# A change to a kernel

A Trainium2 kernel in Tile for eight cores. Each change is traced through the code before it is run; then its result is given, and at the end why.

## The inputs

From the reference program:

~~~python
kernel_name = 'mk_seq_preln_d1_jaxref_r8_fae5c9'
_drawn_inputs = setup_float32
def setup_float32(seed: int=0):
    np.random.seed(seed)
    _w = jnp.asarray
    def _L0_attn_setup():
        import math
        import jax, jax.numpy as jnp
        import numpy as np
        B, T, D = (2, 256, 256)
        H = 16
        HD = D // H
        key = jax.random.key(0)
        k1, k2, k3 = jax.random.split(key, 3)
        x = jax.random.normal(k1, (B, T, D), dtype=jnp.float32)
        w_attn = jax.random.normal(k2, (D, 3 * D), dtype=jnp.float32) * (1.0 / math.sqrt(D))
        w_proj = jax.random.normal(k3, (D, D), dtype=jnp.float32) * (1.0 / math.sqrt(D))
        return {'x': x, 'w_attn': w_attn, 'w_proj': w_proj}
    _L0_attn_in = _L0_attn_setup()
    def _L0_ffn_setup():
        import jax, jax.numpy as jnp
        import numpy as np
        from jax import lax
        H = 256
        I = 128
        E = 32
        K = 4
        SH_I = 256
        EPS = 1e-06
        def _rmsnorm(x, w, eps=EPS):
            var = jnp.mean(jnp.square(x.astype(jnp.float32)), axis=-1, keepdims=True)
            return (x * lax.rsqrt(var + eps)).astype(x.dtype) * w
        key = jax.random.key(0)
        ks = jax.random.split(key, 8)
        s = lambda d: 1.0 / np.sqrt(d)
        return {'x': jax.random.normal(ks[0], (2, 256, H), jnp.float32), 'norm_w': jnp.ones((H,), jnp.float32), 'router_w': jax.random.normal(ks[1], (E, H), jnp.float32) * s(H), 'w1': jax.random.normal(ks[2], (E, H, 2 * I), jnp.float32) * s(H), 'w2': jax.random.normal(ks[3], (E, I, H), jnp.float32) * s(I), 'sg': jax.random.normal(ks[4], (H, SH_I), jnp.float32) * s(H), 'su': jax.random.normal(ks[5], (H, SH_I), jnp.float32) * s(H), 'sd': jax.random.normal(ks[6], (SH_I, H), jnp.float32) * s(SH_I)}
    _L0_ffn_in = _L0_ffn_setup()
    _d = {'L0_attn_x': _L0_attn_in['x'], 'L0_attn_w_attn': _L0_attn_in['w_attn'], 'L0_attn_w_proj': _L0_attn_in['w_proj'], 'L0_ffn_norm_w': _L0_ffn_in['norm_w'], 'L0_ffn_router_w': _L0_ffn_in['router_w'], 'L0_ffn_w1': _L0_ffn_in['w1'], 'L0_ffn_w2': _L0_ffn_in['w2'], 'L0_ffn_sg': _L0_ffn_in['sg'], 'L0_ffn_su': _L0_ffn_in['su'], 'L0_ffn_sd': _L0_ffn_in['sd']}
    _x0 = _d['L0_attn_x']
    _d['L0_attn_x'] = jax.random.normal(jax.random.fold_in(jax.random.key(0), 1), (1, 1024, 256), dtype=_x0.dtype)
    del _x0
    return _d
def setup_float32(seed=0):
    import zlib
    import numpy as np
    out = dict(_drawn_inputs(seed))
    spreads = {'L0_ffn_norm_w': (1.0, 0.2)}
    factors = {}
    for name, (base, spread) in spreads.items():
        noise = np.random.default_rng([zlib.crc32(name.encode()), seed]).standard_normal(out[name].shape)
        drawn = base * np.exp(spread * noise) if base else spread * noise
        out[name] = jnp.asarray(drawn.astype(out[name].dtype))
    for name, factor in factors.items():
        out[name] = (out[name] * factor).astype(out[name].dtype)
    return out
def setup_inputs():
    return {k: jnp.asarray(v).astype(jnp.bfloat16) for k, v in setup_float32(0).items()}
~~~

## The kernel

This version passes the check below.

~~~python
from concourse import mybir
import concourse.bass as bass
ACT = mybir.ActivationFunctionType
ALU = mybir.AluOpType
BF = mybir.dt.bfloat16
F32 = mybir.dt.float32
G8 = [list(range(8))]
E = 32
def input_shard_spec():
    return {"L0_attn_x": (None, ("core_a", "core_b", "hbm"), None)}
def kernel(tc, ins, outs):
    nc = tc.nc
    x, wat, wpr = ins["L0_attn_x"], ins["L0_attn_w_attn"], ins["L0_attn_w_proj"]
    out = outs[0]
    PE, DVE, POOL, SP = mybir.EngineType.PE, mybir.EngineType.DVE, mybir.EngineType.Pool, mybir.EngineType.SP
    ACTE = mybir.EngineType.Activation
    from contextlib import ExitStack
    with ExitStack() as es:
        cst = es.enter_context(tc.sbuf_pool(name="cst", bufs=1))
        wk = es.enter_context(tc.sbuf_pool(name="wk", bufs=1))
        rot = es.enter_context(tc.sbuf_pool(name="rot", bufs=3))
        pms = es.enter_context(tc.psum_pool(name="pms", bufs=1))
        pacc = es.enter_context(tc.psum_pool(name="pacc", bufs=1))
        es2 = es.enter_context(ExitStack())
        pbig = es2.enter_context(tc.psum_pool(name="pbig", bufs=2))
        es.enter_context(tc.manual_schedule(engines={PE, DVE, POOL, ACTE, SP}))
        xs = cst.tile([128, 256], BF, name="xs")
        nc.sync.dma_start(out=xs[:], in_=x[0])
        watt = cst.tile([128, 2, 768], BF, name="watt")
        nc.scalar.dma_start(out=watt[:], in_=wat[:, :].rearrange("(k p) c -> p k c", p=128))
        rws = cst.tile([E, 256], BF, name="rws")
        nc.sync.dma_start(out=rws[:], in_=ins["L0_ffn_router_w"][:, :])
        nw = cst.tile([128, 2], BF, name="nw")
        nc.sync.dma_start(out=nw[:], in_=ins["L0_ffn_norm_w"][:].rearrange("(k p) -> p k", p=128))
        wpro = cst.tile([128, 2, 256], BF, name="wpro")
        nc.sync.dma_start(out=wpro[:], in_=wpr[:, :].rearrange("(k p) c -> p k c", p=128))
        wd = []
        def wload(o, i, after=None):
            d = nc.sync.dma_start(out=o, in_=i)
            if after is None and len(wd) >= 10:
                after = wd[-4]
            if after is not None:
                tc.add_manual_dep(d.ins, after.ins.name, mybir.DependencyInfo(
                    mybir.DependencyClass.Sync, mybir.DependencyReason.DATA), reason="pace")
            wd.append(d)
        w1 = cst.tile([128, E + 2, 2, 256], BF, name="w1")
        w2 = cst.tile([128, E + 2, 256], BF, name="w2")
        sg = ins["L0_ffn_sg"][:, :].rearrange("(k p) (s c) -> p s k c", p=128, s=2)
        su = ins["L0_ffn_su"][:, :].rearrange("(k p) (s c) -> p s k c", p=128, s=2)
        for s in range(2):
            wload(w1[:, s, :, 0:128], sg[:, s])
            wload(w1[:, s, :, 128:256], su[:, s])
        w1v = ins["L0_ffn_w1"][:, :, :].rearrange("e (k p) c -> p e k c", p=128)
        w2v = ins["L0_ffn_w2"][:, :, :].rearrange("e p c -> p e c")
        wload(w1[:, 2:4], w1v[:, 0:2])
        wload(w2[:, 0:2, :], ins["L0_ffn_sd"][:, :].rearrange("(s p) c -> p s c", p=128))
        wsrc = cst.tile([128, 512], BF, name="wsrc")
        nc.vector.memset(wsrc[:], 0.0)
        wps = pacc.tile([128, 512], F32, name="wps", tag="macc")
        wpst = [wps]
        def warm_pe(n):
            for _ in range(n):
                nc.tensor.matmul(wpst[0][:, 0:256], wsrc[:, 0:128], wsrc[:, 0:256], start=True, stop=True)
        warm_pe(16)
        ident = cst.tile([128, 128], BF, name="ident")
        nc.gpsimd.memset(ident[:], 0.0)
        nc.gpsimd.affine_select(out=ident[:], in_=ident[:], pattern=[[-1, 128]], compare_op=ALU.not_equal,
                                fill=1.0, base=0, channel_multiplier=1)
        mhalf = cst.tile([128, 1], F32, name="mhalf")
        nc.gpsimd.memset(mhalf[:], -0.5)
        cmask = cst.tile([128, 128], BF, name="cmask")
        nc.gpsimd.memset(cmask[:], 3e38)
        nc.gpsimd.affine_select(out=cmask[:], in_=cmask[:], pattern=[[1, 128]], compare_op=ALU.is_ge,
                                fill=0.0, base=0, channel_multiplier=-1)
        hsel = cst.tile([128, 8], BF, name="hsel")
        nc.gpsimd.memset(hsel[:], 1.0)
        nc.gpsimd.affine_select(out=hsel[:], in_=hsel[:], pattern=[[-16, 8]], compare_op=ALU.is_ge,
                                fill=0.0, base=0, channel_multiplier=1)
        nc.gpsimd.affine_select(out=hsel[:], in_=hsel[:], pattern=[[16, 8]], compare_op=ALU.is_ge,
                                fill=0.0, base=15, channel_multiplier=-1)
        vaug = wk.tile([128, 8, 2, 17], BF, name="vaug")
        nc.vector.memset(vaug[:], 1.0)
        qka = wk.tile([64, 2, 8, 128], BF, name="qka")
        nc.vector.memset(qka[0:33, 1].bitcast(F32), 1.0019378662109375)
        nc.vector.memset(qka[0:33, 0], 0.0)
        warm = cst.tile([1, 1], F32, name="warm")
        nc.scalar.activation(warm[:], mhalf[0:1, :], ACT.Exp)
        def tile_on(sl, shape, dt, name):
            return wk.tile([128] + shape, dt, name=name)[sl]
        def ln_stats(src, sl, nm, mul=1.0, eps=1e-5):
            st = tile_on(sl, [6], F32, f"st{nm}")
            nc.vector.bn_stats(st, src)
            mv = tile_on(sl, [2], F32, f"mv{nm}")
            nc.vector.bn_aggr(mv, st)
            ve = tile_on(sl, [1], F32, f"ve{nm}")
            nc.vector.tensor_scalar(ve, mv[:, 1:2], mul, eps, ALU.mult, ALU.add)
            r = tile_on(sl, [1], F32, f"r{nm}")
            nc.gpsimd.tensor_tensor(r, ve, mhalf[sl, :], ALU.pow)
            return mv, r
        mv0, r0 = ln_stats(xs[:], slice(0, 128), "0")
        chunks = [(0, 4), (4, 8)]
        xrx = wk.tile([128, 256], BF, name="xrx")
        nrx = wk.tile([128, 8], BF, name="nrx")
        yr = [wk.tile([128, 2, 8, 16], BF, name=f"yr{ci}") for ci in range(2)]
        oc = [wk.tile([128, qb - qa, 256], BF, name=f"oc{ci}") for ci, (qa, qb) in enumerate(chunks)]
        cc = es.enter_context(tc.collective(
            replica_groups=G8, shared_outs=[qka[:], vaug[:], xrx[:], nrx[:]] + [t[:] for t in yr] + [t[:] for t in oc], sems=8))
        sqk, sv, sx, sy0, sy1, so0, so1, sf = cc.sems
        sy, so = (sy0, sy1), (so0, so1)
        inc = cc.remote_dma_broadcast_einops(xrx[:], xs[:], remote_sem=sx, rearrange="R (S i) d -> S (R i) d",
                                             sizes=dict(S=8))
        cc.wait_inc(sx, inc, acquire=[xrx[:]])
        xn = wk.tile([128, 256], BF, name="xn")
        nc.vector.tensor_scalar(xn[:], xs[:], mv0[:, 0:1], r0[:, 0:1], ALU.subtract, ALU.mult)
        xnT = wk.tile([128, 2, 128], BF, name="xnT")
        tp = pms.tile([128, 2, 128], BF, name="tp", tag="ms")
        for k in range(2):
            nc.tensor.transpose(tp[:, k, :], xn[:, k * 128:(k + 1) * 128], ident[:])
        nc.vector.tensor_copy(xnT[:], tp[:])
        qkp = [pbig.tile([128, 2, 128], F32, name=f"qkp{g}", tag="big") for g in range(2)]
        vp = pms.tile([128, 256], F32, name="vp", tag="gb")
        for g in range(2):
            for s in range(2):
                c0 = s * 256 + g * 128
                for k in range(2):
                    nc.tensor.matmul(qkp[g][:, s, :], watt[:, k, c0:c0 + 128], xnT[:, k, :], start=k == 0, stop=k == 1)
        for k in range(2):
            nc.tensor.matmul(vp[:], xnT[:, k, :], watt[:, k, 512:768], start=k == 0, stop=k == 1)
        qk = [wk.tile([128, 2, 128], BF, name=f"qk{g}") for g in range(2)]
        nc.vector.tensor_copy(qk[0][:], qkp[0][:])
        nc.scalar.copy(qk[1][:], qkp[1][:])
        vs = wk.tile([128, 256], BF, name="vs")
        evac = nc.vector.tensor_copy(vs[:], vp[:])
        wload(w1[:, 4:6], w1v[:, 2:4], after=evac)
        wload(w2[:, 2:4], w2v[:, 0:2])
        wload(w2[:, 4:6], w2v[:, 2:4])
        for b in range(4, E, 2):
            wload(w1[:, 2 + b:4 + b], w1v[:, b:b + 2])
            if b % 4 == 2:
                wload(w2[:, b:b + 4], w2v[:, b - 2:b + 2])
        inc = 0
        for g in range(2):
            inc += cc.remote_dma_broadcast_einops(qka[32 * g + 1:32 * g + 17], qk[g][:], remote_sem=sqk,
                                                  rearrange="R (S p) a t -> S p a R t")
        cc.wait_inc(sqk, inc, acquire=[qka[:]])
        inc = cc.remote_dma_broadcast_einops(vaug[:, :, :, 0:16], vs[:].rearrange("t (g s d) -> t g s d", g=2, s=8),
                                             remote_sem=sv, rearrange="R t g S d -> S t R g d")
        cc.wait_inc(sv, inc, acquire=[vaug[:]])
        nps = pms.tile([128, 2, 2, 8], F32, name="nps", tag="ms")
        sq = wk.tile([128, 2, 2, 128], BF, name="sq")
        for g in range(2):
            nc.vector.tensor_tensor(sq[:, g], qk[g][:], qk[g][:], ALU.mult)
            for a in range(2):
                nc.tensor.matmul(nps[:, g, a, :], sq[:, g, a, :], hsel[:], start=True, stop=True)
        nmax = wk.tile([128, 1], BF, name="nmax")
        nc.vector.tensor_reduce(nmax[:], nps[:], mybir.AxisListType.XYZ, ALU.max)
        inc = cc.remote_dma_broadcast_einops(nrx[:].rearrange("p (r f) -> p r f", f=1), nmax[:], remote_sem=sf,
                                             repeat="R p f -> S p R f")
        cc.wait_inc(sf, inc, acquire=[nrx[:]])
        rwT = cst.tile([128, 2, E], BF, name="rwT")
        tpr = pms.tile([128, 2, E], BF, name="tpr", tag="ms")
        for k in range(2):
            nc.tensor.transpose(tpr[:, k, :], rws[:, k * 128:(k + 1) * 128], ident[0:E, 0:E])
        nc.vector.tensor_copy(rwT[:], tpr[:])
        yps = {}
        sps, allpt, ran, exped, masked, summed = {}, {}, [], set(), set(), set()
        def scores(ci, kb):
            u = (ci, kb)
            qa, qb = chunks[ci]
            q0 = max(qa, kb)
            N = (qb - q0) * 128
            sp = sps[u] = pbig.tile([128, 2, 512], F32, name="sp", tag="big")
            for h in range(2):
                r = slice(32 * h, 32 * h + 17)
                nc.tensor.matmul(sp[:, h, 0:N], qka[r, 1, kb, :], qka[r, 0, q0:qb, :], start=True, stop=True)
            ran.append(u)
        def exps(ci, kb):
            u = (ci, kb)
            qa, qb = chunks[ci]
            N = (qb - max(qa, kb)) * 128
            if u not in allpt:
                allpt[u] = rot.tile([128, 2, 512], BF, name="pt", tag="pt", bufs=6)
            nc.scalar.activation(allpt[u][:, :, 0:N], sps[u][:, :, 0:N], ACT.Exp, scale=0.25)
            exped.add(u)
        def mask(ci, kb):
            u = (ci, kb)
            if kb >= chunks[ci][0]:
                nc.vector.tensor_tensor(allpt[u][:, :, 0:128], allpt[u][:, :, 0:128],
                                        cmask[:].unsqueeze(1).broadcast_to([128, 2, 128]), ALU.min)
            masked.add(u)
        def values(ci, kb):
            u = (ci, kb)
            qa, qb = chunks[ci]
            q0 = max(qa, kb)
            if ci not in yps:
                yps[ci] = pacc.tile([128, qb - qa, 2, 17], F32, name=f"yps{ci}", tag="yacc")
            for qt in range(q0, qb):
                for h in range(2):
                    nc.tensor.matmul(yps[ci][:, qt - qa, h, :], allpt[u][:, h, (qt - q0) * 128:(qt - q0 + 1) * 128],
                                     vaug[:, kb, h, :], start=kb == 0 and qt == qa and h == 0, stop=kb == qt,
                                     skip_group_check=True)
            summed.add(u)
        ys = {}
        def yout(ci):
            qa, qb = chunks[ci]
            nq = qb - qa
            rec = wk.tile([128, nq, 2, 1], F32, name=f"rec{ci}")
            nc.vector.reciprocal(rec[:], yps[ci][:, :, :, 16:17])
            y = ys[ci] = wk.tile([128, nq, 2, 16], BF, name=f"y{ci}")
            nc.vector.tensor_tensor(y[:], yps[ci][:, :, :, 0:16], rec[:].broadcast_to([128, nq, 2, 16]), ALU.mult)
        def ysend(ci):
            qa, qb = chunks[ci]
            y = ys[ci]
            inc = 0
            for g in range(2):
                inc += cc.remote_dma_broadcast_einops(yr[ci][16 * qa:16 * qb, g], y[:, :, g, :], remote_sem=sy[ci],
                                                      rearrange="R (S i) q d -> S (q i) R d", sizes=dict(S=8))
            cc.wait_inc(sy[ci], inc, acquire=[yr[ci][:]])
        def guard(step):
            if step == 3:
                red = gd["red"] = wk.tile([128, 1], BF, name="red")
                nc.vector.tensor_reduce(red[:], nrx[:], mybir.AxisListType.X, ALU.max)
            elif step == 4:
                rps = gd["rps"] = pms.tile([1, 128], F32, name="rps", tag="ms")
                nc.tensor.matmul(rps[:], gd["red"][:], ident[:], start=True, stop=True)
            elif step == 5:
                m1 = wk.tile([1, 1], F32, name="m1")
                nc.vector.tensor_reduce(m1[:], gd["rps"][:], mybir.AxisListType.X, ALU.max)
                fl = gd["fl"] = wk.tile([1, 1], mybir.dt.int32, name="fl")
                nc.vector.tensor_scalar(fl[:], m1[:], 280.0, None, ALU.is_gt)
            elif step == 6:
                gd["rv"] = nc.values_load(gd["fl"][:], engines=[PE, DVE, POOL, ACTE])
            else:
                with tc.If(gd["rv"] > 0):
                    shift()
                    for u in list(ran):
                        again(*u)
        def bank(h):
            return (pms if h == 0 else pacc).tile([128, 4, 128], F32, name=f"fb{h}", tag=("gb", "macc")[h])
        def shift():
            qmask = wk.tile([128, 128], F32, name="qmask")
            nc.gpsimd.memset(qmask[:], 3e38)
            nc.gpsimd.affine_select(out=qmask[:], in_=qmask[:], pattern=[[-1, 128]], compare_op=ALU.is_ge,
                                    fill=-1e30, base=0, channel_multiplier=1)
            mx = wk.tile([128, 2, 16], F32, name="mx")
            nc.gpsimd.memset(mx[:], -3e38)
            for h in range(2):
                r = slice(32 * h, 32 * h + 17)
                for qt in range(8):
                    for b in range(qt // 4 + 1):
                        sp = bank(b)
                        w = min(4, qt + 1 - 4 * b)
                        nc.tensor.matmul(sp[:, 0:w, :], qka[r, 0, qt, :], qka[r, 1, 4 * b:4 * b + w, :], start=True, stop=True)
                        if b == qt // 4:
                            nc.vector.tensor_tensor(sp[:, qt % 4, :], sp[:, qt % 4, :], qmask[:], ALU.min)
                        nc.vector.tensor_reduce(mx[:, b, 8 * h + qt:8 * h + qt + 1], sp[:, 0:w, :],
                                                mybir.AxisListType.XY, ALU.max)
            nc.vector.tensor_tensor(mx[:, 0], mx[:, 0], mx[:, 1], ALU.max)
            nmx = wk.tile([128, 16], BF, name="nmx")
            nc.vector.tensor_scalar(nmx[:], mx[:, 0], -1.0, None, ALU.mult)
            for h in range(2):
                for b in range(2):
                    sp = bank(b)
                    row = slice(32 * h, 32 * h + 1)
                    for t in range(4):
                        c = 8 * h + 4 * b + t
                        nc.tensor.matmul(sp[row, t, :], nmx[:, c:c + 1], ident[:], start=True, stop=True)
                    nc.vector.tensor_copy(qka[row, 0, 4 * b:4 * b + 4, :], sp[row])
        def again(ci, kb):
            u = (ci, kb)
            qa, qb = chunks[ci]
            q0 = max(qa, kb)
            n = qb - q0
            for h in range(2):
                r = slice(32 * h, 32 * h + 17)
                sp = bank(h)[:, 0:n, :] if u in exped else sps[u][:, h, 0:n * 128]
                nc.tensor.matmul(sp, qka[r, 1, kb, :], qka[r, 0, q0:qb, :], start=True, stop=True)
                if u in exped:
                    nc.scalar.activation(allpt[u][:, h, 0:n * 128], sp, ACT.Exp, scale=0.25)
            if u in masked:
                mask(*u)
            if u in summed:
                values(*u)
        gd = {}
        units = [(ci, kb) for ci, (qa, qb) in enumerate(chunks) for kb in range(qb)]
        st = [dict(), dict()]
        def pre(ci):
            c = st[ci]
            qa, qb = chunks[ci]
            T = (qb - qa) * 16
            sl = slice(16 * qa, 16 * qb)
            idt = ident[sl, sl]
            yT = wk.tile([128, 2, T], BF, name=f"yT{ci}")
            tp = pms.tile([128, 2, T], BF, name="tpy", tag="ms")
            for g in range(2):
                nc.tensor.transpose(tp[:, g, :], yr[ci][sl, g], idt)
            yield "T1"
            nc.vector.tensor_copy(yT[:], tp[:])
            yield "T1c"
            pp = pms.tile([128, 256], F32, name="pp", tag="ms")[sl]
            for g in range(2):
                nc.tensor.matmul(pp, yT[:, g, :], wpro[:, g, :], start=g == 0, stop=g == 1)
            x1 = tile_on(sl, [256], F32, f"x1{ci}")
            yield "T2"
            nc.vector.tensor_tensor(x1, pp, xrx[sl], ALU.add)
            yield "x1"
            s6 = tile_on(sl, [6], F32, f"s6{ci}")
            nc.vector.bn_stats(s6, x1)
            yield "bn"
            mv = tile_on(sl, [2], F32, f"mvc{ci}")
            nc.vector.bn_aggr(mv, s6)
            ve2 = tile_on(sl, [2], F32, f"ve2{ci}")
            r2 = tile_on(sl, [2], F32, f"r2{ci}")
            nc.vector.tensor_scalar(ve2[:, 0:1], mv[:, 1:2], 1.0 + 1e-6, 1e-11, ALU.mult, ALU.add)
            yield "ag"
            nc.gpsimd.tensor_tensor(r2[:, 0:1], ve2[:, 0:1], mhalf[sl, :], ALU.pow)
            yield "pw"
            h0 = tile_on(sl, [256], BF, f"h0{ci}")
            nc.vector.tensor_scalar(h0, x1, mv[:, 0:1], r2[:, 0:1], ALU.subtract, ALU.mult)
            yield "h0"
            tph = pms.tile([128, 2, T], BF, name="tph", tag="ms")
            for k in range(2):
                nc.tensor.transpose(tph[:, k, :], h0[:, k * 128:(k + 1) * 128], idt)
            yield "T3"
            hT = c["hT"] = wk.tile([128, 2, T], BF, name=f"hT{ci}")
            nc.vector.tensor_tensor(hT[:], tph[:], nw[:].unsqueeze(2).broadcast_to([128, 2, T]), ALU.mult)
            yield "hT"
            lp = pms.tile([128, E], F32, name="lp", tag="ms")[sl]
            for k in range(2):
                nc.tensor.matmul(lp, hT[:, k, :], rwT[:, k, :], start=k == 0, stop=k == 1)
            yield "rt"
            top = tile_on(sl, [8], F32, f"top{ci}")
            nc.vector.max(top, lp)
            nm = tile_on(sl, [1], F32, f"nm{ci}")
            nc.vector.tensor_scalar(nm, top[:, 0:1], -0.5, None, ALU.mult)
            yield "tp"
            th = tile_on(sl, [E], F32, f"th{ci}")
            nc.scalar.activation(th, lp, ACT.Tanh, bias=nm[:, 0:1], scale=0.5)
            yield "ex"
            ex = tile_on(sl, [E], F32, f"ex{ci}")
            nc.vector.tensor_scalar(ex, th, -1.0, 1.0, ALU.mult, ALU.add)
            nc.vector.reciprocal(ex, ex)
            nc.vector.scalar_tensor_tensor(ex, th, 1.0, ex, ALU.add, ALU.mult)
            gs = tile_on(sl, [1], F32, f"gs{ci}")
            gm = tile_on(sl, [E], F32, f"gm{ci}")
            nc.vector.scalar_tensor_tensor(gm, lp, top[:, 3:4], ex, ALU.is_ge, ALU.mult, accum_out=gs)
            gr = tile_on(sl, [1], F32, f"gr{ci}")
            nc.vector.reciprocal(gr, gs)
            gt = tile_on(sl, [E], BF, f"gt{ci}")
            nc.vector.tensor_scalar(gt, gm, gr[:, 0:1], None, ALU.mult)
            yield "gt"
            tg = pms.tile([E, T], BF, name="tg", tag="ms")
            nc.tensor.transpose(tg[:], gt, idt)
            yield "T5"
            gT = c["gT"] = wk.tile([E, T], BF, name=f"gT{ci}")
            nc.vector.tensor_copy(gT[:], tg[:])
            yield "gT"
            nc.gpsimd.tensor_scalar(ve2[:, 1:2], mv[:, 1:2], 1e-5, None, ALU.add)
            nc.gpsimd.tensor_tensor(r2[:, 1:2], ve2[:, 1:2], mhalf[sl, :], ALU.pow)
            res = c["res"] = tile_on(sl, [256], F32, f"res{ci}")
            nc.gpsimd.tensor_scalar(res, x1, mv[:, 0:1], r2[:, 1:2], ALU.subtract, ALU.mult)
            nc.gpsimd.tensor_tensor(res, res, x1, ALU.add)
            yield "rs"
        GE = 8
        groups = [(0, 2)] + [(e, min(GE, E + 2 - e)) for e in range(2, E + 2, GE)]
        bufs = {}
        pmoe = []
        def moe_up(g):
            ci, gi = seq[g]
            e, n = groups[gi]
            if not pmoe:
                es2.close()
                pmoe.append(es2.enter_context(tc.psum_pool(name="pmoe", bufs=2)))
            gu = [pmoe[0].tile([128, GE, 64], F32, name=f"gu{s}", tag=f"gu{s}") for s in range(2)]
            bufs[g] = dict(gu=gu)
            for s in range(2):
                for j in range(n):
                    for k in range(2):
                        nc.tensor.matmul(gu[s][:, j, :], w1[:, e + j, k, s * 128:(s + 1) * 128], st[ci]["hT"][:, k, :],
                                         start=k == 0, stop=k == 1)
        def moe_silu(g):
            n, b = groups[seq[g][1]][1], bufs[g]
            b["a"] = rot.tile([128, GE, 64], BF, name="a", tag="a", bufs=4)
            nc.scalar.activation(b["a"][:, 0:n], b["gu"][0][:, 0:n], ACT.Silu)
        def moe_gates(g):
            ci, gi = seq[g]
            e, n = groups[gi]
            b = bufs[g]
            gb = b["gb"] = pms.tile([128, GE, 64], F32, name="gb", tag="gb")
            for j in range(n):
                nc.tensor.matmul(gb[:, j, :], ident[0:E, e - 2 + j:e - 1 + j].broadcast_to([E, 128]), st[ci]["gT"][:],
                                 start=True, stop=True)
        def moe_gcopy(g):
            n, b = groups[seq[g][1]][1], bufs[g]
            b["gbs"] = rot.tile([128, GE, 64], BF, name="gbs", tag="gbs", bufs=4)
            nc.scalar.copy(b["gbs"][:, 0:n], b["gb"][:, 0:n])
        def moe_mul(g):
            n, b = groups[seq[g][1]][1], bufs[g]
            a = b["a"][:, 0:n]
            nc.vector.tensor_tensor(a, a, b["gu"][1][:, 0:n], ALU.mult)
        def moe_gmul(g):
            n, b = groups[seq[g][1]][1], bufs[g]
            a = b["a"][:, 0:n]
            nc.vector.tensor_tensor(a, a, b["gbs"][:, 0:n], ALU.mult)
        def moe_down(g):
            ci, gi = seq[g]
            a = bufs[g]["a"]
            c = st[ci]
            e, n = groups[gi]
            if gi == 0:
                c["yacc"] = pacc.tile([128, 2, 64], F32, name=f"yacc{ci}", tag="macc")
            for j in range(n):
                for d in range(2):
                    nc.tensor.matmul(c["yacc"][:, d, :], w2[:, e + j, d * 128:(d + 1) * 128], a[:, j, :],
                                     start=e + j == 0 and d == 0, stop=e + j == E + 1, skip_group_check=True)
        def fin(ci):
            c = st[ci]
            qa, qb = chunks[ci]
            nq = qb - qa
            T = nq * 16
            sl = slice(16 * qa, 16 * qb)
            yT2 = wk.tile([128, 2, T], BF, name=f"yT2{ci}")
            nc.vector.tensor_copy(yT2[:], c["yacc"][:])
            yield "f1"
            tpo = pms.tile([128, 256], BF, name="tpo", tag="ms")[sl]
            for d in range(2):
                nc.tensor.transpose(tpo[:, d * 128:(d + 1) * 128], yT2[:, d, :], ident[:])
            yield "f2"
            o = tile_on(sl, [256], BF, f"o{ci}")
            nc.vector.tensor_tensor(o, tpo, c["res"], ALU.add)
            yield "f3"
            inc = cc.remote_dma_broadcast_einops(oc[ci][:], o, remote_sem=so[ci],
                                                 repeat="R (q i) d -> S (R i) q d", sizes=dict(q=nq))
            cc.wait_inc(so[ci], inc, acquire=[oc[ci][:]])
            nc.sync.dma_start(out=out[0, qa * 128:qb * 128, :].rearrange("(q p) d -> p q d", p=128), in_=oc[ci][:])
            yield "f4"
        ng = len(groups)
        seq = [(ci, gi) for ci in range(2) for gi in range(ng)]
        unit_ops = dict(S=scores, E=exps, M=mask, V=values)
        chunk_ops = dict(n=yout, x=ysend)
        moe_ops = dict(u=moe_up, t=moe_silu, g=moe_gates, c=moe_gcopy, m=moe_mul, q=moe_gmul, d=moe_down)
        chains = {"a": pre(0), "b": pre(1), "A": fin(0), "B": fin(1)}
        def run(words):
            for w in words.split():
                if ":" in w:
                    got = next(chains[w[0]])
                    assert got == w[2:], (got, w)
                elif w[0] == "G":
                    guard(int(w[1:]))
                elif w[0] == "P":
                    nc.scalar.activation(warm[:], mhalf[0:1, :], ACT.Silu)
                elif w[0] == "W":
                    if 1 in ys and len(wpst) == 1:
                        wpst.insert(0, pacc.tile([128, 512], F32, name="wps2", tag="yacc"))
                    warm_pe(int(w[1:]))
                elif w[0] in unit_ops:
                    unit_ops[w[0]]("AB".index(w[1]), int(w[2:]))
                elif w[0] in chunk_ops:
                    chunk_ops[w[0]]("AB".index(w[1]))
                else:
                    moe_ops[w[0]](int(w[1:]))
        run("""SA0 SA1 EA0 G3 G4 G5 G6 EA1 SA2 MA0 VA0 EA2 MA1 SA3 VA1 EA3 MA2 SB0 MA3 SB1 EB0 VA2 VA3 G7 nA EB1
               SB2 xA VB0 EB2 SB3 VB1 EB3 SB4 VB2 a:T1 EB4 SB5 a:T1c VB3 a:T2 EB5 MB4 SB6 a:x1 VB4 EB6 SB7 MB5 a:bn
               VB5 EB7 MB6 P MB7 VB6 a:ag VB7 nB a:pw xB a:h0 a:T3 a:hT a:rt u0 a:tp u1 a:ex t0 a:gt m0 t1 b:T1 u2
               b:T1c m1 b:T2 t2 u3 b:x1 m2 b:bn a:T5 d0 b:ag t3 a:gT u4 b:pw m3 a:rs b:h0 g1 t4 b:T3 c1 b:hT m4
               b:rt u5 g2 b:tp u6 c2 q1 b:ex q2 b:gt g3 d1 c3 d2 t5 g4 q3 t6 b:T5 m5 d3 b:gT c4 m6 b:rs u7 q4 u8 t7
               m7 d4 g6 A:f1 t8 u9 c6 m8 g7 q6 d5 A:f2 c7 d6 A:f3 t9 q7 g8 A:f4 d7 c8 m9 g9 q8 d8 c9 q9 d9 B:f1
               B:f2 B:f3 B:f4""")
~~~

## The check

Each version is built for the chip and then run in the instruction-level simulator with its race detector on. The run must end, and the outputs must be finite and agree with the reference within bounds. A version can fail by a data race, a semaphore race, a deadlock, NaN or inf, wrong values, a read of memory that it has not written, or a refusal by the build. The simulator fills memory that was never written with NaN and refuses most reads of bytes that still belong to an earlier tile. Tile gives a tile its slot at its first write; tiles of one tag take their slots in the order in which the code first writes them, while other ready work may be reordered; a deadlock over slots is found when the kernel is built.

## Change 1, to the kernel above

~~~diff
--- before.py
+++ after.py
@@ -459,10 +459,10 @@
                     chunk_ops[w[0]]("AB".index(w[1]))
                 else:
                     moe_ops[w[0]](int(w[1:]))
-        run("""SA0 SA1 EA0 G3 G4 G5 G6 EA1 SA2 MA0 VA0 EA2 MA1 SA3 VA1 EA3 MA2 SB0 MA3 SB1 EB0 VA2 VA3 G7 nA EB1
-               SB2 xA VB0 EB2 SB3 VB1 EB3 SB4 VB2 a:T1 EB4 SB5 a:T1c VB3 a:T2 EB5 MB4 SB6 a:x1 VB4 EB6 SB7 MB5 a:bn
-               VB5 EB7 MB6 P MB7 VB6 a:ag VB7 nB a:pw xB a:h0 a:T3 a:hT a:rt u0 a:tp u1 a:ex t0 a:gt m0 t1 b:T1 u2
-               b:T1c m1 b:T2 t2 u3 b:x1 m2 b:bn a:T5 d0 b:ag t3 a:gT u4 b:pw m3 a:rs b:h0 g1 t4 b:T3 c1 b:hT m4
-               b:rt u5 g2 b:tp u6 c2 q1 b:ex q2 b:gt g3 d1 c3 d2 t5 g4 q3 t6 b:T5 m5 d3 b:gT c4 m6 b:rs u7 q4 u8 t7
-               m7 d4 g6 A:f1 t8 u9 c6 m8 g7 q6 d5 A:f2 c7 d6 A:f3 t9 q7 g8 A:f4 d7 c8 m9 g9 q8 d8 c9 q9 d9 B:f1
-               B:f2 B:f3 B:f4""")
+        run("""G3 SA0 SA1 EA0 EA1 MA0 SA2 MA1 EA2 G4 MA2 VA0 SA3 VA1 SB0 EA3 VA2 MA3 EB0 VA3 nA SB1 VB0 SB2 EB1 SB3
+               G5 xA EB2 a:T1 EB3 SB4 a:T1c a:T2 a:x1 SB5 EB4 VB1 VB2 a:bn SB6 EB5 EB6 SB7 EB7 MB4 VB3 a:ag MB5 MB6
+               a:pw a:h0 VB4 P MB7 VB5 VB6 a:T3 VB7 a:hT nB a:rt a:tp a:ex G6 xB u0 t0 a:gt u1 b:T1 m0 b:T1c t1
+               b:T2 m1 u2 b:x1 t2 a:T5 d0 b:bn a:gT b:ag m2 g1 u3 b:pw c1 g2 b:h0 b:T3 q1 b:hT d1 c2 a:rs q2 b:rt
+               b:tp t3 b:ex g3 d2 m3 b:gt u4 c3 t4 g4 u5 b:T5 t5 c4 q3 m4 m5 b:gT d3 q4 u6 t6 g6 d4 c6 u7 t7 m6 g7
+               c7 u8 b:rs m7 g8 u9 q6 A:f1 t8 c8 m8 d5 A:f2 g9 t9 q7 q8 A:f3 d6 d7 c9 d8 m9 q9 d9 A:f4 B:f1 B:f2
+               B:f3 B:f4 G7""")
~~~

### Trace

1. The diff has one hunk, the word string passed to `run`.
   - It moves `G3` to the front and spreads `G4`, `G5`, `G6` out to later places (`rps` in tag `ms`; `red`, `m1`, `fl`; the register `rv`).
   - It reorders the S/E/M/V words (tags `big` bufs=2, `pt` bufs=6, `yacc` bufs=1) and `nA`, `xA`, `nB`, `xB` (semaphores `sy0`, `sy1`).
   - It reorders the a/b chains (tag `ms`) and the expert words u, t, g, c, m, q, d (tags `gu0`, `gu1`, `gb`, `macc`, `a`, `gbs`).
   - It moves `G7` from after `VA3` to the very last word.
   - No function, shape or tile declaration changes.

2. Guard steps 3 to 6. `G3` reads `nrx`, whose wait `cc.wait_inc(sf, inc, acquire=[nrx[:]])` stands before `run`. `G4` writes `rps` in tag `ms` and `G5` reads it. Does another `ms` tile come between them? The words between are M, V, S, E and `nA`; none allocates in `ms`, and the first, `tpy`, comes at `a:T1`, after `G5`. `G6` loads `fl`, written at `G5`. This part closes.

3. Tag `big`, two slots. The S order is A0, A1, A2, A3, B0 to B7, and for each S it is enough that the E two places earlier is queued before it. SA2 follows EA0, SA3 follows EA1, SB0 follows EA2, SB1 follows EA3, SB2 follows EB0, SB3 follows EB1, SB4 follows EB2, SB5 follows EB3, SB6 follows EB4, SB7 follows EB5. All hold, so for the straight-line words `big` rotates.

4. Tag `pt`, six slots, straight-line words only. The E order gives twelve tiles: A0 to A3, then B0 to B7. The seventh, EB2, needs A0's slot, and `VA0` precedes it. EB5 needs A3's, after `VA3`; EB6 needs B0's, after `VB0`; EB7 needs B1's, after `VB1`. Masks MB4 to MB7 precede VB4 to VB7. Counting only these readers, the tag rotates.

5. Tag `ms`, one slot. `a:rt` writes `lp`, read at `a:tp`, `a:ex` and `a:gt`; the next `ms` tile is at `b:T1`, after `a:gt`. `a:T5` comes after `b:x1` has read `pp`, and `b:T3` comes after `a:gT` has read `tg`. `b:rt` to `b:gt` has no `ms` tile in between, and `A:f2` follows `b:gT`. This closes.

6. Expert words. Tag `gb` runs g1 c1 g2 c2 g3 c3 g4 c4 g6 c6 g7 c7 g8 c8 g9 c9, strictly alternating. `d0` starts `yacc0` in tag `macc`, `d4` precedes `A:f1`, and `d5`, which starts `yacc1`, follows `A:f1`. `gT` for chunk 0 exists before `g1` (`a:gT`) and for chunk 1 before `g6` (`b:gT`). `u5` follows `b:hT`. Each q follows its m and c and precedes its d. Nothing blocks here.

7. `G7` at the end. Its body is `shift()` followed by `for u in list(ran): again(*u)`. When this Python runs, `ran` holds all 12 units, and `exped` and `summed` hold all 12 too. In the version before, `G7` came after SA0 to SA3, SB0, SB1, with EA0 to EA3 and EB0 done: five `pt` tiles, within six slots; only `yps0` existed; and SB1 was rewritten in `sps`. What does the moved body touch now?

8. For u=(0,0), `again` executes `nc.scalar.activation(allpt[u][:, h, 0:n * 128], sp, ACT.Exp, scale=0.25)`, so it writes A0's `pt` tile, and `values(*u)` reads it and writes `yps[0]`. The last trip, u=(1,7), does the same on B7's tile and `yps[1]`. All twelve `pt` tiles and both `yps` tiles therefore have an accessor inside the `If`, whether or not the flag is set at run time, because the accesses are traced at build.

9. Can the `If` be ordered ahead of the words before it? The kernel is under `tc.manual_schedule(engines={PE, DVE, POOL, ACTE, SP})`, and the `If` is one discrete unit. By data it also follows VA0 and everything else it rewrites. Its PE and Activation instructions stand behind all earlier ones.

10. Slot trace for `yacc`, bufs=1. `yps0` takes the slot at VA0. Its release depends on all its accessors, which now include the `values` calls inside `G7`. `yps1` is first written by VB0, which stands long before `G7` on PE. VB0 waits for the release of `yps0`, the release waits for `G7`, and `G7` follows VB0. In the version before, the order was VA3, `G7`, `nA`, then VB0, so the release came first. Here a cycle closes.

11. Same trace for `pt`. The first six tiles A0 to A3, B0, B1 fill the slots. EB2 needs A0's slot, whose release now waits for the activation inside `G7`. That instruction stands behind EB2 on the Activation engine. This is a second cycle, independent of the first. The straight-line counts of steps 3 to 6 do not help, because step 4 left the `If` accessors out.

12. Could the closed `pbig` pool fail first? `es2.close()` runs at `u0`, and `again` touches `sps[u]` only for units not in `exped`. Since all are in `exped`, it takes `bank(h)` instead, from tags `gb` and `macc`. Those are new tiles after `gb` and `yacc1`, last read at `c9` and `B:f1`, so they come after their tags' earlier tiles. No stale read arises there.

13. Would the values be wrong instead? With the flag at 0 the body is skipped and the output would not depend on it, but slot allocation happens at build and does not know the flag. Collisions on PSUM banks are likewise not reached.

14. Weighing: the cycles on `yacc` and `pt` are certain on every schedule, because order on PE and Activation is fixed and each release waits for a unit placed last. The rest of the reordering closes. The forecast is a slot deadlock found while the kernel is built, at the first write of `yps1` or of the seventh `pt` tile.

Verdict before the run: it deadlocks (chance of passing: 5 in 100).

### Result

The version deadlocked.

~~~text
concourse.bass_interp.DeadlockException: Deadlock detected!
Tile yps1_324 (needed by I-325, InstMatmult from kernel.py::199) is waiting for a slot of tag 'yacc' of pool 'pacc' (bufs=1); all of that tag's slots are held by yps0_285.
If the tiles on a line above must be live at the same time, raise bufs= for their tag or give some of them another tag.
Core 0, ins I-326, InstMatmult from kernel.py::199 deadlocked waiting for instruction I-325, InstMatmult from kernel.py::199 to start in instruction I-326
Core 0, ins I-327, InstMatmult from kernel.py::199 deadlocked waiting for instruction I-326, InstMatmult from kernel.py::199 to start in instruction I-327
Core 0, ins I-329, InstMatmult from kernel.py::199 deadlocked waiting for instruction I-327, InstMatmult from kernels/tile_own_a
~~~

## Trying a fix

Step 10 found it: I-325 is the first matmul of `VB0`, and `yps0_285` keeps the only `yacc` slot until the last word, `G7`. The repair must run `G5 G6 G7` between `VA3` and `nA`, before step 11's `EB2` too, so that `yout` reads redone sums.

~~~diff
--- before.py
+++ after.py
@@ -460,9 +460,9 @@
                 else:
                     moe_ops[w[0]](int(w[1:]))
-        run("""G3 SA0 SA1 EA0 EA1 MA0 SA2 MA1 EA2 G4 MA2 VA0 SA3 VA1 SB0 EA3 VA2 MA3 EB0 VA3 nA SB1 VB0 SB2 EB1 SB3
-               G5 xA EB2 a:T1 EB3 SB4 a:T1c a:T2 a:x1 SB5 EB4 VB1 VB2 a:bn SB6 EB5 EB6 SB7 EB7 MB4 VB3 a:ag MB5 MB6
-               a:pw a:h0 VB4 P MB7 VB5 VB6 a:T3 VB7 a:hT nB a:rt a:tp a:ex G6 xB u0 t0 a:gt u1 b:T1 m0 b:T1c t1
+        run("""G3 SA0 SA1 EA0 EA1 MA0 SA2 MA1 EA2 G4 MA2 VA0 SA3 VA1 SB0 EA3 VA2 MA3 EB0 VA3 G5 G6 G7 nA SB1 VB0 SB2 EB1 SB3
+               xA EB2 a:T1 EB3 SB4 a:T1c a:T2 a:x1 SB5 EB4 VB1 VB2 a:bn SB6 EB5 EB6 SB7 EB7 MB4 VB3 a:ag MB5 MB6
+               a:pw a:h0 VB4 P MB7 VB5 VB6 a:T3 VB7 a:hT nB a:rt a:tp a:ex xB u0 t0 a:gt u1 b:T1 m0 b:T1c t1
                b:T2 m1 u2 b:x1 t2 a:T5 d0 b:bn a:gT b:ag m2 g1 u3 b:pw c1 g2 b:h0 b:T3 q1 b:hT d1 c2 a:rs q2 b:rt
                b:tp t3 b:ex g3 d2 m3 b:gt u4 c3 t4 g4 u5 b:T5 t5 c4 q3 m4 m5 b:gT d3 q4 u6 t6 g6 d4 c6 u7 t7 m6 g7
                c7 u8 b:rs m7 g8 u9 q6 A:f1 t8 c8 m8 d5 A:f2 g9 t9 q7 q8 A:f3 d6 d7 c9 d8 m9 q9 d9 A:f4 B:f1 B:f2
-               B:f3 B:f4 G7""")
+               B:f3 B:f4""")
~~~

At the moved `G7`, `ran` holds A0 to A3 and B0, all in `exped`: five `pt` tiles, only `yps0`, and no `sps` tile. `nA` then frees `yacc` before `VB0`, and A0's `pt` slot is free for `EB2`. `bank` uses `gb` and `macc` before `g1` and `d0`. Recounting `big`, `ms`, `gu0`, `gu1`, `a` and `gbs` finds every release ahead of its reuse. The remaining risk is a fault elsewhere in the reordered words that the deadlock hid. Chance of passing: 91 in 100.

The patched version passed the check.

The run confirms that the build finds slots for the patched order and that its outputs pass; it was not run on a chip. Nothing printed shows the flag set in that run, so the pass does not by itself show that the redone sums are right. The patch cures the fault and keeps the other reordering, but gives up the late places of `G5`, `G6` and `G7`, and so any work queued between them. The try's "must run `G5 G6 G7` between `VA3` and `nA`" is too strict: after `VA1`, with `G4` already done, would also serve. No run tested the moves singly.

## Why change 1 failed

The deciding rule is the language's: a slot is released only after every accessor, and accesses inside `tc.If(gd["rv"] > 0)` are traced whatever the flag holds at run time. `tag="yacc"` with `bufs=1` and the order that `tc.manual_schedule` fixes come from the code. Before the change, `G7` and `nA` both stood ahead of `VB0`, so `yps0` had its last accessor before `yps1` was first written.

On a chip. The build stops while the instructions are being ordered, so no program exists and nothing reaches a chip.

The trace in hindsight. Steps 8 to 10 decided it, and they hold: the moved block accesses `yps0`, it stands behind the earlier words, and `VB0` needs the slot before it. Step 6 leaves the tags `gu0`, `gu1`, `a` and `gbs` largely uncounted; recounted, their order holds, and the patched version passes with these words in the same order. Step 14 left two places open; the result settles on `yps1`. Step 11's second cycle on `pt` follows from the same lines but was not shown by a message of its own. The patched version lacks it, because its `G7` touches five `pt` tiles, A0 to A3 and B0, and stands before `EB2`. Step 13 weighs the values only with the flag at 0. With the flag set, a `G7` in last place would redo the sums only after `nA`, `nB` and the sends had used them; the patch puts it ahead of `nA`. The verdict does not rest on the flag.

To carry over. When instructions that touch earlier tiles again, inside a conditional block or not, are moved later in a fixed engine order, list every tile it now accesses and check that no later tile of the same tag must be first written before it with too few `bufs`.
